# A change to a kernel

A Trainium2 kernel in Tile. Each change is traced through the code before it is run; then its result is given, and at the end why.

## The reference

~~~python
import numpy as np
import jax
import jax.numpy as jnp
def _softmax(x, axis=-1):
    return jax.nn.softmax(x, axis=axis)
def _gelu(x):
    return jax.nn.gelu(x, approximate=True)
def _silu(x):
    return jax.nn.silu(x)
def _sigmoid(x):
    return jax.nn.sigmoid(x)
def _layernorm(x, axis=-1, eps=1e-5):
    m = jnp.mean(x, axis=axis, keepdims=True)
    v = jnp.var(x, axis=axis, keepdims=True)
    return (x - m) / jnp.sqrt(v + eps)
def _scatter_add(tgt, idx, src, axis=0):
    return tgt.at[idx].add(src)
def _segment_sum(src, seg, n):
    return jax.ops.segment_sum(src, seg, n)
kernel_name = 'mk_rec_standalone_d1_rec_d1349f'
def setup_inputs(seed: int = 0):
    np.random.seed(seed)
    _w = jnp.asarray
    def _rec_inputs():
        import jax
        import jax.numpy as jnp
        _rk = jax.random.key(seed)
        r_inputs = 7.22013e-05 + 1.00017 * jax.random.normal(jax.random.fold_in(_rk, 1), (1024, 32, 128), jnp.float32)
        return r_inputs
    r_inputs = _rec_inputs()
    def _L0_rec_setup():
        import jax, jax.numpy as jnp
        import numpy as np
        import itertools
        FIELD_SIZE = 32
        EMBED_SIZE = 128
        _pairs = np.array(list(itertools.combinations(range(FIELD_SIZE), 2)), dtype=np.int32)
        I_IDX = jnp.asarray(_pairs[:, 0])
        J_IDX = jnp.asarray(_pairs[:, 1])
        key = jax.random.key(seed)
        k1, k2 = jax.random.split(key)
        B = 2048
        P = FIELD_SIZE * (FIELD_SIZE - 1) // 2
        inputs = jax.random.normal(k1, (B, FIELD_SIZE, EMBED_SIZE), dtype=jnp.float32)
        W = jax.random.normal(k2, (P, EMBED_SIZE, EMBED_SIZE), dtype=jnp.float32) * (1.0 / np.sqrt(EMBED_SIZE))
        return {'inputs': inputs, 'W': W}
    _L0_rec_all = _L0_rec_setup()
    _L0_rec_in = {k: v for k, v in _L0_rec_all.items() if k in ('W', )}
    del _L0_rec_all
    return {
        "r_inputs": r_inputs,
        "L0_rec_W": _L0_rec_in["W"],
    }
def reference(r_inputs, L0_rec_W):
    import jax
    import jax.numpy as jnp
    def _L0_rec_ref(inputs, W):
        import jax, jax.numpy as jnp
        import numpy as np
        import itertools
        FIELD_SIZE = 32
        EMBED_SIZE = 128
        _pairs = np.array(list(itertools.combinations(range(FIELD_SIZE), 2)), dtype=np.int32)
        I_IDX = jnp.asarray(_pairs[:, 0])
        J_IDX = jnp.asarray(_pairs[:, 1])
        v_i = inputs[:, I_IDX, :]
        v_j = inputs[:, J_IDX, :]
        transformed = jnp.einsum('bpd,ped->bpe', v_i, W)
        return transformed * v_j
    y = _L0_rec_ref(r_inputs, L0_rec_W)
    return y
~~~

## The kernel

This version passes the check below.

~~~python
from contextlib import ExitStack
import concourse.bass as bass
import concourse.tile as tile
from concourse import mybir
from concourse._compat import with_exitstack
F32 = mybir.dt.float32
F32R = mybir.dt.float32r
ALU = mybir.AluOpType
P = 128
NF = 32
NQ = NF * (NF - 1) // 2
BT = 1024
HB = 512
WC = 4
EPS = 2.0**-12
NATIVE = 5
LAG = 3
def _pairs():
    return [(i, j) for i in range(NF - 2, -1, -1) for j in range(i + 1, NF)]
@with_exitstack
def kernel_body(
    ctx: ExitStack,
    tc: tile.TileContext,
    xt: bass.AP,
    wt: bass.AP,
    out: bass.AP,
):
    nc = tc.nc
    pairs = _pairs()
    nchunk = NQ // WC
    xpool = ctx.enter_context(tc.tile_pool(name="x", bufs=1))
    spool = ctx.enter_context(tc.tile_pool(name="xs", bufs=2))
    rpool = ctx.enter_context(tc.tile_pool(name="wr", bufs=4))
    wpool = ctx.enter_context(tc.tile_pool(name="ws", bufs=3))
    tpool = ctx.enter_context(tc.tile_pool(name="tmp", bufs=2))
    opool = ctx.enter_context(tc.tile_pool(name="o", bufs=6))
    ppool = ctx.enter_context(tc.tile_pool(name="ps", bufs=8, space=bass.MemoryType.PSUM))
    x_sb = {}
    def load_x(f, pieces=1, eng=None):
        x_sb[f] = xpool.tile([P, BT], F32, tag=f"x{f}", name=f"x_{f}")
        s = BT // pieces
        for k in range(pieces):
            (eng or nc.sync).dma_start(out=x_sb[f][:, k * s : (k + 1) * s], in_=xt[:, f, k * s : (k + 1) * s])
    w_raw = {}
    def load_w(c, splits=(0, WC)):
        w_raw[c] = rpool.tile([P, WC, P], F32, tag="w", name=f"w_{c}")
        for a, b in zip(splits, splits[1:]):
            nc.sync.dma_start(out=w_raw[c][:, a:b, :], in_=wt[:, c * WC + a : c * WC + b, :])
    w_s = {}
    def split_w(c):
        raw = w_raw[c].rearrange("p q e -> p (q e)")
        h, l, d = [wpool.tile([P, WC * P], F32R, tag=t, name=f"{t}_{c}") for t in ("wh", "wl", "wd")]
        hs = tpool.tile([P, WC * P], F32, tag="t", name=f"whs_{c}")
        nc.scalar.mul(h, raw, 1.0 - 2.0**-13)
        nc.gpsimd.tensor_tensor(l, raw, h.bitcast(F32), ALU.subtract)
        nc.gpsimd.tensor_scalar(hs, h.bitcast(F32), EPS, 1.0, ALU.mult, ALU.mult)
        nc.gpsimd.tensor_tensor(d, l.bitcast(F32), hs, ALU.subtract)
        w_s[c] = (h, l, d)
    x_s = {}
    def split_x(f):
        h, l, d = [spool.tile([P, BT], F32R, tag=t, name=f"{t}_{f}") for t in ("xh", "xl", "xd")]
        for a in range(0, BT, HB):
            s = slice(a, a + HB)
            ls = tpool.tile([P, HB], F32, tag="t", name=f"xls_{f}_{a}")
            nc.scalar.mul(h[:, s], x_sb[f][:, s], 1.0 - 2.0**-13)
            nc.gpsimd.tensor_tensor(ls, x_sb[f][:, s], h[:, s].bitcast(F32), ALU.subtract)
            nc.gpsimd.tensor_scalar(l[:, s], ls, 1.0 / EPS, 1.0, ALU.mult, ALU.mult)
            nc.gpsimd.tensor_tensor(d[:, s], h[:, s].bitcast(F32), l[:, s].bitcast(F32), ALU.subtract)
        x_s[f] = (h, l, d)
    nq0 = NATIVE * (NATIVE + 1) // 2
    c0 = nq0 // WC
    load_w(0, (0, 1, WC))
    load_x(NF - 2, 2, nc.scalar)
    load_x(NF - 1, 2, nc.scalar)
    load_x(NF - 3)
    load_w(1)
    for f in (NF - 4, NF - 5):
        load_x(f)
    load_w(2)
    po, ots = {}, {}
    ctx.enter_context(tc.manual_schedule())
    def first(u):
        q, h = divmod(u, 2)
        i, c = pairs[q][0], q // WC
        r = slice(q % WC * P, (q % WC + 1) * P)
        s = slice(h * HB, (h + 1) * HB)
        po[u] = ppool.tile([P, HB], F32, tag="po", name=f"po_{u}")
        if q < nq0:
            nc.tensor.matmul(po[u], w_raw[c][:, q % WC, :], x_sb[i][:, s], start=True, stop=True)
        else:
            for t in (0, 1):
                nc.tensor.matmul(po[u], w_s[c][t][:, r], x_s[i][t][:, s], start=t == 0, stop=t == 1)
            nc.scalar.mul(po[u], po[u], 1.0 + EPS)
    def second(u):
        q, h = divmod(u, 2)
        i, j = pairs[q]
        r = slice(q % WC * P, (q % WC + 1) * P)
        s = slice(h * HB, (h + 1) * HB)
        if q >= nq0:
            nc.tensor.matmul(
                po[u], w_s[q // WC][2][:, r], x_s[i][2][:, s], start=False, stop=True, skip_group_check=True
            )
        if h == 0:
            ots[q] = opool.tile([P, BT], F32, tag="ot", name=f"ot_{q}")
        nc.vector.tensor_tensor(ots[q][:, s], po.pop(u), x_sb[j][:, s], ALU.mult)
        if q >= NQ - 2:
            nc.sync.dma_start(out=out[q, :, s], in_=ots[q][:, s])
        elif h == 1:
            nc.sync.dma_start(out=out[q], in_=ots[q])
    for u in range(2 * NQ + LAG):
        if u < 2 * NQ:
            q = u // 2
            i, j = pairs[q]
            c = q // WC
            if u % (2 * WC) == 0:
                if c + 3 < nchunk:
                    load_w(c + 3)
                for k in [c + 2] if c > 0 else [0, 1, 2]:
                    if c0 <= k < nchunk:
                        split_w(k)
            if u % 2 == 0 and j == i + 1:
                f = i - 4 if i < NF - 2 else NF - 6
                if f >= 0:
                    load_x(f)
                if 0 <= i - 1 < NF - 1 - NATIVE:
                    split_x(i - 1)
            first(u)
        if u >= LAG:
            second(u - LAG)
def kernel(**inputs):
    import numpy as _np
    import concourse.bacc as _bacc
    from concourse.bass_utils import run_bass_kernel_spmd as _run
    perm = _np.array([i * (2 * NF - 1 - i) // 2 + j - i - 1 for i, j in _pairs()])
    x = _np.asarray(inputs["r_inputs"])
    w = _np.asarray(inputs["L0_rec_W"])
    xt = _np.ascontiguousarray(x.transpose(2, 1, 0))
    wt = _np.ascontiguousarray(w[perm].transpose(2, 0, 1))
    nc = _bacc.Bacc("TRN2", target_bir_lowering=False, num_devices=1)
    arrays, args = {}, []
    for name, a in (("xt", xt), ("wt", wt)):
        arrays[f"in_{name}_dram"] = a
        args.append(nc.dram_tensor(f"in_{name}_dram", a.shape, mybir.dt.from_np(a.dtype), kind="ExternalInput").ap())
    args.append(nc.dram_tensor("out_0_dram", (NQ, P, BT), F32, kind="ExternalOutput").ap())
    with tile.TileContext(nc) as tc:
        kernel_body(tc, *args)
    r = _run(nc, [arrays], core_ids=[0])
    got = r.results[0]["out_0_dram"]
    y = _np.empty((BT, NQ, P), _np.float32)
    y[:, perm, :] = got.transpose(2, 0, 1)
    return y
~~~

## The check

Each version is built for the chip and then run in the instruction-level simulator with its race detector on. The run must end, and the outputs must be finite and agree with the reference within bounds. A version can fail by a data race, a semaphore race, a deadlock, NaN or inf, wrong values, a read of memory that it has not written, or a refusal by the build. The simulator fills memory that was never written with NaN and refuses most reads of bytes that still belong to an earlier tile. Tile gives a tile its slot at its first write; tiles of one tag take their slots in the order in which the code first writes them, while other ready work may be reordered; a deadlock over slots is found when the kernel is built.

## Change 1, to the kernel above

~~~diff
--- before.py
+++ after.py
@@ -14,7 +14,9 @@
 WC = 4
 EPS = 2.0**-12
 NATIVE = 5
-LAG = 3
+LAG = 2
+WLEAD = 4
+XLEAD = 3
 def _pairs():
     return [(i, j) for i in range(NF - 2, -1, -1) for j in range(i + 1, NF)]
 @with_exitstack
@@ -30,11 +32,11 @@
     nchunk = NQ // WC
     xpool = ctx.enter_context(tc.tile_pool(name="x", bufs=1))
     spool = ctx.enter_context(tc.tile_pool(name="xs", bufs=2))
-    rpool = ctx.enter_context(tc.tile_pool(name="wr", bufs=4))
+    rpool = ctx.enter_context(tc.tile_pool(name="wr", bufs=5))
     wpool = ctx.enter_context(tc.tile_pool(name="ws", bufs=3))
     tpool = ctx.enter_context(tc.tile_pool(name="tmp", bufs=2))
-    opool = ctx.enter_context(tc.tile_pool(name="o", bufs=6))
-    ppool = ctx.enter_context(tc.tile_pool(name="ps", bufs=8, space=bass.MemoryType.PSUM))
+    opool = ctx.enter_context(tc.tile_pool(name="o", bufs=5))
+    ppool = ctx.enter_context(tc.tile_pool(name="ps", bufs=4, space=bass.MemoryType.PSUM))
     x_sb = {}
     def load_x(f, pieces=1, eng=None):
         x_sb[f] = xpool.tile([P, BT], F32, tag=f"x{f}", name=f"x_{f}")
@@ -57,40 +59,50 @@
         nc.gpsimd.tensor_tensor(d, l.bitcast(F32), hs, ALU.subtract)
         w_s[c] = (h, l, d)
     x_s = {}
-    def split_x(f):
-        h, l, d = [spool.tile([P, BT], F32R, tag=t, name=f"{t}_{f}") for t in ("xh", "xl", "xd")]
-        for a in range(0, BT, HB):
-            s = slice(a, a + HB)
-            ls = tpool.tile([P, HB], F32, tag="t", name=f"xls_{f}_{a}")
-            nc.scalar.mul(h[:, s], x_sb[f][:, s], 1.0 - 2.0**-13)
-            nc.gpsimd.tensor_tensor(ls, x_sb[f][:, s], h[:, s].bitcast(F32), ALU.subtract)
-            nc.gpsimd.tensor_scalar(l[:, s], ls, 1.0 / EPS, 1.0, ALU.mult, ALU.mult)
-            nc.gpsimd.tensor_tensor(d[:, s], h[:, s].bitcast(F32), l[:, s].bitcast(F32), ALU.subtract)
-        x_s[f] = (h, l, d)
+    def split_x(f, a):
+        if a == 0:
+            x_s[f] = [spool.tile([P, BT], F32R, tag=t, name=f"{t}_{f}") for t in ("xh", "xl", "xd")]
+        s = slice(a, a + HB)
+        h, l, d = [t[:, s] for t in x_s[f]]
+        ls = tpool.tile([P, HB], F32, tag="t", name=f"xls_{f}_{a}")
+        nc.scalar.mul(h, x_sb[f][:, s], 1.0 - 2.0**-13)
+        nc.gpsimd.tensor_tensor(ls, x_sb[f][:, s], h.bitcast(F32), ALU.subtract)
+        nc.gpsimd.tensor_scalar(l, ls, 1.0 / EPS, 1.0, ALU.mult, ALU.mult)
+        nc.gpsimd.tensor_tensor(d, h.bitcast(F32), l.bitcast(F32), ALU.subtract)
     nq0 = NATIVE * (NATIVE + 1) // 2
     c0 = nq0 // WC
+    first_q = {i: q for q, (i, j) in reversed(list(enumerate(pairs)))}
+    todo = []
+    for c in range(c0, nchunk):
+        todo.append(((c - 2) * WC, max(c * WC, nq0), lambda c=c: split_w(c)))
+    for i in range(NF - 2 - NATIVE, -1, -1):
+        for a in range(0, BT, HB):
+            todo.append((first_q.get(i + 2, nq0) if i < NF - 3 - NATIVE else 2, first_q[i], lambda i=i, a=a: split_x(i, a)))
+    todo.sort(key=lambda t: t[1])
     load_w(0, (0, 1, WC))
     load_x(NF - 2, 2, nc.scalar)
     load_x(NF - 1, 2, nc.scalar)
     load_x(NF - 3)
     load_w(1)
-    for f in (NF - 4, NF - 5):
+    for f in range(NF - 4, NF - 4 - XLEAD, -1):
         load_x(f)
-    load_w(2)
+    for c in range(2, WLEAD):
+        load_w(c)
+    ctx.enter_context(tc.manual_schedule())
     po, ots = {}, {}
-    ctx.enter_context(tc.manual_schedule())
     def first(u):
         q, h = divmod(u, 2)
         i, c = pairs[q][0], q // WC
         r = slice(q % WC * P, (q % WC + 1) * P)
         s = slice(h * HB, (h + 1) * HB)
-        po[u] = ppool.tile([P, HB], F32, tag="po", name=f"po_{u}")
+        if h == 0:
+            po[q] = ppool.tile([P, BT], F32, tag="po", name=f"po_{q}")
         if q < nq0:
-            nc.tensor.matmul(po[u], w_raw[c][:, q % WC, :], x_sb[i][:, s], start=True, stop=True)
+            nc.tensor.matmul(po[q][:, s], w_raw[c][:, q % WC, :], x_sb[i][:, s], start=True, stop=True)
         else:
             for t in (0, 1):
-                nc.tensor.matmul(po[u], w_s[c][t][:, r], x_s[i][t][:, s], start=t == 0, stop=t == 1)
-            nc.scalar.mul(po[u], po[u], 1.0 + EPS)
+                nc.tensor.matmul(po[q][:, s], w_s[c][t][:, r], x_s[i][t][:, s], start=t == 0, stop=t == 1)
+            nc.scalar.mul(po[q][:, s], po[q][:, s], 1.0 + EPS)
     def second(u):
         q, h = divmod(u, 2)
         i, j = pairs[q]
@@ -98,35 +110,33 @@
         s = slice(h * HB, (h + 1) * HB)
         if q >= nq0:
             nc.tensor.matmul(
-                po[u], w_s[q // WC][2][:, r], x_s[i][2][:, s], start=False, stop=True, skip_group_check=True
+                po[q][:, s], w_s[q // WC][2][:, r], x_s[i][2][:, s], start=False, stop=True, skip_group_check=True
             )
         if h == 0:
             ots[q] = opool.tile([P, BT], F32, tag="ot", name=f"ot_{q}")
-        nc.vector.tensor_tensor(ots[q][:, s], po.pop(u), x_sb[j][:, s], ALU.mult)
         if q >= NQ - 2:
+            nc.vector.tensor_tensor(ots[q][:, s], po[q][:, s], x_sb[j][:, s], ALU.mult)
             nc.sync.dma_start(out=out[q, :, s], in_=ots[q][:, s])
         elif h == 1:
+            nc.vector.tensor_tensor(ots[q], po.pop(q), x_sb[j], ALU.mult)
             nc.sync.dma_start(out=out[q], in_=ots[q])
     for u in range(2 * NQ + LAG):
+        q = u // 2
+        if u % (2 * WC) == 0 and q // WC + WLEAD < nchunk:
+            load_w(q // WC + WLEAD)
         if u < 2 * NQ:
-            q = u // 2
             i, j = pairs[q]
-            c = q // WC
-            if u % (2 * WC) == 0:
-                if c + 3 < nchunk:
-                    load_w(c + 3)
-                for k in [c + 2] if c > 0 else [0, 1, 2]:
-                    if c0 <= k < nchunk:
-                        split_w(k)
-            if u % 2 == 0 and j == i + 1:
-                f = i - 4 if i < NF - 2 else NF - 6
-                if f >= 0:
-                    load_x(f)
-                if 0 <= i - 1 < NF - 1 - NATIVE:
-                    split_x(i - 1)
+            if u % 2 == 0 and j == i + 1 and 0 <= i - 2 - XLEAD:
+                load_x(i - 2 - XLEAD)
             first(u)
         if u >= LAG:
             second(u - LAG)
+        if u % 2 == 1:
+            ready = [t for t in todo if t[0] <= q]
+            if ready:
+                ready[0][2]()
+                todo.remove(ready[0])
+    assert not todo
 def kernel(**inputs):
     import numpy as _np
     import concourse.bacc as _bacc
~~~

### Trace

1. The hunks, in order.
 - Constants: `LAG` 3→2, new `WLEAD = 4`, `XLEAD = 3`.
 - Pools: `wr` 4→5 slots, `o` 6→5, `ps` 8→4. `xs` stays at 2, `ws` at 3, `tmp` at 2.
 - `split_x(f, a)`: one call now handles one 512-column half. The tiles `xh`, `xl`, `xd` are made at `a == 0`.
 - New `first_q` and `todo`: each split has an earliest `q` and a deadline `q`.
 - Prologue: x fields 28, 27, 26 and raw chunks 0 to 3 are loaded. `manual_schedule` is entered before `po, ots`.
 - `first`: `po` becomes one `[P, BT]` fp32 tile per pair.
 - `second`: VectorE multiplies the whole 1024 columns at `h == 1`, except for the last two pairs.
 - Main loop: `load_w(c+4)`, `load_x(i-5)`, and one `todo` item after each odd `u`.

2. SBUF bytes per partition: x 32·4096 = 131072; xs 6·4096 = 24576; wr 5·2048 = 10240; ws 9·2048 = 18432; tmp 2·2048 = 4096; o 5·4096 = 20480. The sum is 208896. The Trainium skill's SBUF page gives about 208 KiB usable, so about 3,900 bytes remain. PSUM: 4 tiles of 4096 bytes is 16384, exactly the eight banks.

3. Does a matmul cross a bank in the wider `po`? `po[q][:, s]` with `s` of 512 fp32 columns is 2048 bytes, starting at 0 or 2048 of a two-bank tile. Each half is one bank with its own `start=t == 0`, so the second half's `start` clears bits only in its own bank. The later `second` matmul with `start=False` finds that bank's bits set. Closed.

4. Is the wide VectorE multiply legal and complete? It has one PSUM input, one SBUF input and an fp32 SBUF output. At `h == 1` both halves' last matmuls are emitted: `second(2q)` ran one `u` earlier. For q = 494 and 495 the half-wise branch runs and `po` is not popped, so both halves find it. `ots[q]` is made at `h == 0` and first written at `h == 1` in ordinary pairs. Every column is written before `out[q]` leaves.

5. Raw weight slots. Chunks 0–3 come in the prologue, chunk 4 at q = 0, chunk 5 at q = 4. Chunk 5 takes chunk 0's slot, and chunk 0's native matmuls (q = 0..3) are already emitted. In the middle, chunk c+4 at q = 4c takes c−1's slot, whose split has an earliest q of 4(c−3). At u = 992, q // WC + 4 = 128 is not below 124. Closed.

6. x loads. At the start of i the loop loads i−5: 25 at q = 0, 24 at q = 1, 23 at q = 3, down to 0 at i = 5. Each field has its own tag. Every x_sb name exists before the split or matmul that reads it.

7. The `todo` order by hand. `first_q`: the reversed enumeration leaves the smallest q, so 30:0, 29:1, 28:3, 27:6, 26:10, 25:15, 24:21, 23:28. Items sorted by deadline, as (earliest, deadline): w3 (4,15), x25a (2,15), x25b, w4 (8,16), w5 (12,20), x24a (2,21), x24b, w6 (16,24), w7 (20,28), x23a (15,28), x23b, w8 (24,32). One is taken per q:
 - q = 2: x25a; q = 3: x25b; q = 4: w3.
 - q = 5: x24a; q = 6: x24b; q = 8: w4; q = 12: w5.
 - q = 15: w6 is not yet allowed, x23a is (`first_q.get(i + 2, nq0)` = `first_q[25]` = 15), so x23a runs.
 - q = 16: w6; q = 17: x23b.
 All operands needed at q = 15 exist: w3 and both halves of x25.

8. Which slot does x23a take? `spool` has `bufs=2`. The `xh` tiles in write order are 25, 24, 23, so `xh_23` needs the slot of `xh_25`. Field 25 is used for q = 15..20: `first` reads `x_s[25][0]` up to u = 41. x23a is emitted after `first(31)` and `second(29)`, with five of the six pairs of field 25 still to come. In the code before the change, `split_x(i - 1)` stood at the start of group i. There all `first` reads of i+1 were emitted and only the lagging reads of `xd` remained, which blocked GpSimd alone. Here the split comes one whole group earlier.

9. Does the early wait close a cycle? The first write of `xh_23` is `nc.scalar.mul(h, x_sb[f][:, s], ...)` on ScalarE. It waits for the release of `xh_25`, so for the TensorE matmul of u = 41. Behind it on ScalarE stands `nc.scalar.mul(po[q][:, s], po[q][:, s], 1.0 + EPS)` for u = 32. The Trainium skill's TensorE page calls ScalarE's queue strict FIFO, so with the written order kept that multiply cannot pass the stalled one.

10. TensorE side. Its matmuls start in program order: first(32), second(30), first(33), second(31), first(34), second(32). `second(32)` accumulates onto `po[16]` after ScalarE's scaling of it, which sits behind the stalled `h` write. first(35) to first(41) come after `second(32)`, so the read that would free `xh_25` never issues. The cycle is: ScalarE `xh_23` → TensorE first(41) → TensorE second(32) → ScalarE scale(32) → ScalarE `xh_23`.

11. Could PSUM depth or another order avoid it? `po` offers a second cycle: po_20 needs po_16's slot, which needs the same scaling. Only emitting the scalings of q = 16..20 ahead of the `xh_23` write would break both. The block sits under `tc.manual_schedule()`, which suggests that the written order holds. If ready work did overtake, this version could run. The same pattern recurs for each later field: field i is split from `first_q[i+2]`, while field i+2 still holds the slot.

12. Weight splits: c takes c−3's slot from q = 4(c−2), when all `first` reads of c−3 are emitted. Only `wd` reads of the lagging `second` calls remain, and they hold up GpSimd alone. No cycle there.

13. Weighing: space, PSUM banks, weight slots and loads close. The x split at q = 15 asks for a slot whose readers stand behind it through ScalarE and TensorE. With the written order kept this is certain and met before any value is wrong, since Tile would wait rather than overwrite. The forecast is a deadlock over the `xh` slot, found at build. The remaining doubt is how far the scheduler may reorder.

Verdict before the run: it deadlocks (chance of passing: 13 in 100).

### Result

The version deadlocked.

~~~text
DeadlockException: Deadlock detected!
Tile xh_23_268 (needed by I-272, InstActivation from kernel.py::68) is waiting for a slot of tag 'xh' of pool 'xs' (bufs=2); all of that tag's slots are held by xh_24_165, xh_25_122.
If the tiles on a line above must be live at the same time, raise bufs= for their tag or give some of them another tag.
  line 155, in kernel: with tile.TileContext(nc) as tc:
~~~

## Trying a fix

Steps 8 to 10 found it: `xh_23` of I-272, with `bufs=2`, waits while `xh_24` and `xh_25` hold tag `xh`. The repair must delay each split until field i+2 is used up; a third slot would exceed step 2's remaining bytes, about 3,900.

~~~diff
--- before.py
+++ after.py
@@ -78,5 +78,5 @@
     for i in range(NF - 2 - NATIVE, -1, -1):
         for a in range(0, BT, HB):
-            todo.append((first_q.get(i + 2, nq0) if i < NF - 3 - NATIVE else 2, first_q[i], lambda i=i, a=a: split_x(i, a)))
+            todo.append((first_q.get(i + 1, nq0) if i < NF - 3 - NATIVE else 2, first_q[i], lambda i=i, a=a: split_x(i, a)))
     todo.sort(key=lambda t: t[1])
     load_w(0, (0, 1, WC))
~~~

Field 23 now splits at q = 21 and 22, before its deadline 28. After u = 43, `second(41)` has been emitted, so every read of field 25 precedes the write that takes its slot. Later groups are longer, and two halves plus one weight chunk per four pairs fit before each deadline, so `todo` empties. Space is unchanged. The remaining risk is a race or wrong value in the wide `po` tile that the deadlock hid. Chance of passing: 88 in 100.

The patched version passed the check.

The pass confirms that the later split ends the wait on `xh`, and finds no fault behind it; the patched version was not run on a chip. The patch cures the fault and gives up the start one group earlier. "Must delay each split" is too strong: fields 25 and 24 keep earliest q 2.

## Why change 1 failed

The deciding rule is Tile's: a slot comes back only after its tile's last reader, and here the instructions follow the written order of `manual_schedule()`. Before the change, `split_x(i - 1)` stood at the start of group i, after all `first` reads of field i+1, whose slot it took; the `xd` reads still to come held up GpSimd alone. The ScalarE and TensorE links are read from the code.

On a chip. The build stops while the instructions are being ordered, so no program exists and nothing reaches a chip.

The trace in hindsight. The cause was reached correctly. Steps 7 and 8 decided it, by running `todo` by hand and counting field 25's remaining reads; steps 9 and 10 closed the cycle. Step 12 is false in "Only `wd` reads of the lagging `second` calls remain": with `LAG = 2` the split at q = 4(c−2) follows `second(2q − 1)`, the last half of pair 4c−9, which is the last pair of chunk c−3, so no read remains. Its finding of no cycle stands, and the patched version passed with these weight times unchanged. Step 11's doubt, whether overtaking work could save the order, is settled by the message: it did not. Step 11's second cycle, through `po`, hangs on the same stalled scaling and went with the repair. Step 11 is too strong in "Only emitting the scalings of q = 16..20 ahead": on TensorE `first(41)` stands behind `second(38)` but ahead of `second(39)`, so the scalings up to u = 38 ahead of the `xh_23` write would be enough.

To carry over. When tile production is moved, check for each tag whether a read of the tile `bufs` generations back is written after the new tile's first write. Such a read is a deadlock, where all of the tag's slots stay held, if it depends on that write itself or on work that stands behind that write on its in-order engine; the lagging `xd` reads before the change did not.
